# A change to a kernel

A Trainium2 kernel in raw Bass. Each change is traced through the code before it is run; then its result is given, and at the end why.

## The inputs

From the reference program:

~~~python
kernel_name = 'mk_vit_tower_cls_d1_tok_img768_r4_acf3f7'
~~~

The reference program's inputs, by name, type and shape:

~~~text
x: float32 [64, 3, 224, 224]
cls_tok: float32 [1, 1, 192]
L0_tok_ln_gamma: float32 [3840]
L0_tok_ln_beta: float32 [3840]
L0_tok_W: float32 [3840, 192]
L0_tok_b: float32 [192]
L0_attn_W_qkv: float32 [192, 576]
L0_attn_b_qkv: float32 [576]
L0_attn_W_out: float32 [192, 192]
L0_attn_b_out: float32 [192]
L0_ffn_switch_w: float32 [192, 8]
L0_ffn_switch_b: float32 [8]
L0_ffn_w1: float32 [8, 192, 768]
L0_ffn_b1: float32 [8, 768]
L0_ffn_w2: float32 [8, 768, 192]
L0_ffn_b2: float32 [8, 192]
~~~

## The kernel

This version passes the check below. Parts that the changes do not touch are left out, as marked.

~~~python
from contextlib import ExitStack
import concourse.bass as bass
from concourse import mybir
F32, F16, U32 = mybir.dt.float32, mybir.dt.float16, mybir.dt.uint32
ALU, ACT, AX = mybir.AluOpType, mybir.ActivationFunctionType, mybir.AxisListType
P = 128
IMAGES, SIDE, PATCH, CH = 64, 14, 16, 3
PATCHES = SIDE * SIDE
TOK = PATCHES + 1
REST = PATCHES - P
D, HEADS, HD = 192, 12, 16
TERMS = PATCH * PATCH * CH * 5
KP, KT, SHIFTS = 121, 8, 5
GT = 256
EXPERTS, FF = 8, 768
NTOK = IMAGES * TOK
CAP = int(1.25 * NTOK / EXPERTS)
# ... lines 18 to 25 stand in the diff
REGION = (NTOK // P + 3) * P
DUMMY = EXPERTS * REGION
# ... lines 28 to 30 left out
C_ID, C_TRI, C_COS, C_SIN, C_MULT, C_TOKN, C_VALID, C_FAR, C_SLOT, C_IOTA, C_SQUARE, C_CENTRE = 0, 128, 256, 1024, 1792, 1793, 1795, 1797, 1799, 1807, 1815, 1816
# ... lines 32 to 51 left out
def wait(eng, sem, value):
    if not (isinstance(value, int) and value <= 0):
        eng.wait_ge(sem, value)
def build(nc, xt, wraw, graw, braw, tokb, cls, wqkv, bqkv, wout, bout, wsw, bsw, w1, b1, w2, b2, consts, consts3, out):
    ctx = ExitStack()
    with ctx:
        sb = lambda name, shape, dt=F32: area.enter_context(nc.sbuf_tensor(name, shape, dt))
        area = ctx
        S = Sems(nc, ctx)
        hp = nc.dram_tensor("hp", (IMAGES * PATCHES, D), F32).ap()
        cst = sb("cst", [P, N_CONST])
        ident = cst[:, C_ID:C_ID + P]
        idh = sb("idh", [P, P], F16)
        oneh = sb("oneh", [P, P], F16)
        pall = sb("pall", [P, 2, 2, IMAGES])
        ps = ctx.enter_context(nc.psum_tensor("ps", [P, 8, 512], F32))
# ... lines 68 to 70 left out
        xss = sb("xss", [KP, GT])
# ... lines 72 to 75 left out
        ones = sb("ones", [P, P])
        wfs = sb("wfs", [KP, 2, KT, D + 1], F16)
        xs = sb("xs", [KP, 2, KT, GT], F16)
# ... lines 79 to 82 left out
        hx = sb("hx", [P, 2, 2, D])
        hr = sb("hr", [P, 2, 2, D])
# ... lines 85 to 100 stand in the diff
        qk = sb("qk", [P, 2, 2 * D])
        qks = sb("qks", [P, 2, 2, 2 * HEADS, 4, HD], F16)
        kms = sb("kms", [P, 2, 6, 2, 256], F16)
        qt = sb("qt", [P, 6, 256], F16)
        q2t = sb("q2t", [P, 6, 256], F16)
        va = sb("va", [P, 2, 2, HEADS, 32])
        pt = sb("pt", [P, 2, HEADS, TOK])
# ... lines 108 to 115 left out
        oh = sb("oh", [P, 2, 2, EXPERTS], F16)
        cum = sb("cum", [P, 2, 2, EXPERTS], F16)
# ... lines 118 to 121 left out
        tokn = sb("tokn", [P, 2])
        records = nc.dram_tensor("records", (DUMMY + PT, REC), F32).ap()
# ... lines 124 to 129 stand in the diff
        onef = sb("onef", [P, P])
        prow = sb("prow", [IMAGES, 2, TOK])
        cols = {n: sb(n, [P, 1]) for n in ("cnt", "n_e", "ntile", "end", "start", "vrow", "lo", "stepc", "cand", "took", "below", "room", "lim", "cutc")}
# ... lines 133 to 186 left out
        def _(sp):
            sp.dma_start(wr[:, :, :, :], wraw).then_inc(S["w_in"], 16)
            sp.dma_start(gb[:, 0, :, :], graw).then_inc(S["g_in"], 16)
            sp.dma_start(gb[:, 1, :, :], braw).then_inc(S["b_in"], 16)
# ... lines 191 to 202 stand in the diff
                    sp.dma_start(a[REST:REST + 1, q, 1, :], cls).then_inc(S["cls_in"], 16)
            def image_in(s, p, half):
                (a, b, m, c, d), (on_a, on_b, on_m, on_c, on_d) = images_of(s)
# ... lines 206 to 212 left out
                if on_a:
# ... lines 214 to 216 left out
                    sp.dma_start(hp[bass.ds(PATCHES * a + P, REST), :], hx[0:REST, p, 1, :]).then_inc(S[f"hp_out{p}"], 16)
                if on_c:
                    sp.wait_ge(S[f"hp_out{1 - p}"], 32 * (half if p else half - 1))
                    carried(sp)
                    wait(sp, S["h2"], c - 1)
                    carried(sp)
                    sp.dma_start(hr[:, 1 - p, 0, :], hp[bass.ds(PATCHES * c, P), :]).then_inc(S[f"hr_in{1 - p}"], 16)
                    sp.dma_start(hr[0:REST, 1 - p, 1, :], hp[bass.ds(PATCHES * c + P, REST), :]).then_inc(S[f"hr_in{1 - p}"], 16)
            run_images(sp, image_in)
# ... lines 226 to 253 stand in the diff
                        wait(pool, S["embed"], 4 * (s + 1))
                        at = slice(KT // 2, KT)
                        pool.tensor_tensor(xs[:, 1, at, 0:PATCHES], xb[:, 1 - p, at, 0:PATCHES], xs[:, 0, at, 0:PATCHES], ALU.subtract).then_inc(S["xs_lo1"], 1)
                def pixels():
                    if embeds(s):
# ... lines 259 to 261 left out
                        pool.tensor_tensor(part(0), part(0), part(KT // 2), ALU.add).then_inc(S["sqh"], 1)
# ... lines 263 to 266 left out
                def rstd_0():
                    if embeds(s):
                        pool.wait_ge(S["var"], s + 2)
                        pool.tensor_tensor(xst[:, 1 - p, 3, :], xst[:, 1 - p, 2, :], mhalf[:, :], ALU.pow).then_inc(S["rstd"], 1)
                def no_maxima():
                    if on_b:
                        wait(pool, S["q2_ps"], 2 * (b - 1))
                        carried(pool)
                        pool.memset(qks[:, 1 - p, :, 0:HEADS, 3, 0:2], 0.0).then_inc(S["m_zero"], 1)
                def numbers():
# ... lines 277 to 279 left out
                        pool.tensor_copy(rec[:, p, :, REC - 1].bitcast(U32), tokn[:, :]).then_inc(S["tok"], 1)
                        pool.wait_ge(S["tok"], 2 * d + 1)
                        carried(pool)
                        pool.tensor_scalar(tokn[:, :], tokn[:, :], float(TOK), None, ALU.add).then_inc(S["tok"], 1)
# ... lines 284 to 289 left out
                        pool.tensor_tensor(rec[:, p, :, D + 1], mve[:, 1, :], mhalf[:, :], ALU.pow).then_inc(S["ln2_rstd"], 1)
                        pool.tensor_copy(rec[:, p, :, D], mv[:, 1, :, 0]).then_inc(S["rec_m"], 1)
                def rstd_1():
                    if on_a:
                        pool.wait_ge(S["ln1_mv"], 2 * (a + 1))
                        carried(pool)
                        pool.tensor_scalar(mve[:, 0, :], mv[:, 0, :, 1], EPS, None, ALU.add).then_inc(S["ln1_var"], 1)
                        pool.wait_ge(S["ln1_var"], a + 1)
                        pool.tensor_tensor(rstd1[:, :], mve[:, 0, :], mhalf[:, :], ALU.pow).then_inc(S["ln1_rstd"], 1)
# ... lines 299 to 302 left out
                def rotated_low(t):
                    if on_b:
                        pool.wait_ge(S["qk_hi"], 2 * b + t + 1)
                        src = qk[:, t, :].rearrange("p (w h r) -> p w h r", w=2, r=HD)
# ... lines 307 to 310 left out
                def counted():
                    if on_d:
                        pool.wait_ge(S["route"], 12 * d + 6)
                        wait(pool, S["prefix"], d)
                        pool.tensor_tensor(cum[:, p, 1, :], cum[:, p, 0, :], oh[:, p, 0, :], ALU.add).then_inc(S["cum"], 1)
                        pool.wait_ge(S["cum"], 2 * d + 1)
                        pool.tensor_tensor(cum[:, 1 - p, 0, :], cum[:, p, 1, :], oh[:, p, 1, :], ALU.add).then_inc(S["cum"], 1)
# ... lines 318 to 323 left out
                def scattered():
                    if on_d:
                        pool.wait_ge(S["route"], 12 * d + 8)
                        pool.wait_ge(S["route"], 12 * d + 12)
                        pool.wait_ge(S["tok"], 2 * d + 1)
                        pool.wait_ge(S["rec_m"], d + 1)
                        pool.wait_ge(S["ln2_rstd"], d + 1)
                        carried(pool)
# ... lines 332 to 351 stand in the diff
        @block.scalar
        def _(act):
            act.wait_ge(S["mem"], 1)
            def step(s, p, half):
                (a, b, m, c, d), (on_a, on_b, on_m, on_c, on_d) = images_of(s)
                def pixels_high():
                    if embeds(s):
                        act.wait_ge(S[f"x_in{1 - p}"], 16 * (half + p + 1))
                        wait(act, S["embed"], 4 * (s + 1))
                        act.activation(xs[:, 0, :, 0:PATCHES], xb[:, 1 - p, :, 0:PATCHES], ACT.Copy).then_inc(S["xs_hi"], 1)
                def square():
                    if embeds(s):
# ... lines 364 to 380 stand in the diff
                        act.wait_ge(S["st_ps"], 12 * c + u + 1)
                        wait(act, S["ctx_ps"], 3 * (c - 1) + g // 2 + 1)
                        act.activation(pt[:, kt, 2 * g:2 * g + 2, :].rearrange("p c n -> p (c n)"), ps[:, 2 + u % 2, 0:2 * TOK],
                                       ACT.Exp, scale=HD ** -0.5).then_inc(S["exp"], 1)
                def context(g):
                    if on_c:
                        act.wait_ge(S["ctx_ps"], 3 * c + g + 1)
                        wait(act, S["ct_ps"], 2 * c)
                        act.activation(ctxt[:, g, 0:TOK], ps[:, 5, 0:TOK], ACT.Copy).then_inc(S["ctx_cp"], 1)
                def keys(u):
                    if on_m:
                        act.wait_ge(S["k_ps"], 2 * m + u + 1)
                        wait(act, S["st_ps"], 12 * (m - 1))
                        act.activation(kms[0:64, p, 3 * u:3 * u + 3, 0, 0:TOK], half6[0:64, 0:3, 0:TOK], ACT.Copy).then_inc(S["k_cpa"], 1)
                def values():
                    if on_m:
                        act.wait_ge(S["v_ps"], m + 1)
                        wait(act, S["ctx_ps"], 3 * (m - 1))
                        act.activation(va[:, p, :, :, 0:HD], ps[:, 4, 0:2 * D].rearrange("p (t h r) -> p t h r", t=2, r=HD),
                                       ACT.Copy).then_inc(S["v_cp"], 1)
                def rotated(t):
                    if on_b:
                        wait(act, S["q2_ps"], 2 * (b - 1))
                        act.wait_ge(S["rope"], 2 * b + t + 1)
                        act.activation(qks[:, 1 - p, t, :, 0, :], qk[:, t, :].rearrange("p (h r) -> p h r", r=HD), ACT.Copy).then_inc(S["qk_hi"], 1)
                def again(t):
                    if on_b:
                        wait(act, S["q2_ps"], 2 * (b - 1))
                        act.wait_ge(S["rope"], 2 * b + t + 1)
                        for w in range(2):
                            act.activation(qks[:, 1 - p, t, HEADS * w:HEADS * (w + 1), 2 - w, :],
                                           qk[:, t, D * w:D * (w + 1)].rearrange("p (h r) -> p h r", r=HD), ACT.Copy).then_inc(S["qk_hi2"], 1)
                def chances():
                    if on_d:
                        act.wait_ge(S["route"], 12 * d + 2)
                        act.activation(le[:, :, :], ld[:, :, :], ACT.Exp).then_inc(S["le"], 1)
                def maxima_high():
                    if on_m:
                        act.wait_ge(S["s_max"], 12 * (m + 1))
                        act.wait_ge(S["q_ps"], 2 * (m + 1))
# ... lines 421 to 455 stand in the diff
        def _(pe):
# ... lines 457 to 459 left out
            for k in range(n):
                last = pe.matmul(ps[:, 6, 0:D], gb[:, 1, k // SHIFTS, k % SHIFTS:k % SHIFTS + 1].broadcast_to([KP, P]),
                                 wr[:, k // SHIFTS, k % SHIFTS, :], start=(k == 0), stop=(k == n - 1))
            last.then_inc(S["bw"], 1)
            pe.wait_ge(S["wf"], KT)
            pe.wait_ge(S["ones"], 2)
            pe.wait_ge(S["c_in"], 16)
# ... lines 467 to 491 stand in the diff
                def embed(i):
                    if embeds(s):
                        t, half_k = i // 2, i % 2
                        if i == 0:
                            wait(pe, S["ho"], 2 * (s + 1))
                            wait(pe, S["t1_cp"], s + 1)
                        if i < 2:
                            pe.wait_ge(S[f"xs_lo{i}"], s + 2)
                        for k in range(KT // 2 * half_k, KT // 2 * (half_k + 1)):
                            for j, (a, w) in enumerate(((0, 0), (0, 1), (1, 0))):
                                last = pe.matmul(ps[:, 6, t * 256:t * 256 + D + 1], xs[:, a, k, t * P:(t + 1) * P], wfs[:, w, k, :],
                                                 start=(k == 0 and j == 0), stop=(k == KT - 1 and j == 2))
                        last.then_inc(S["embed"], 1)
                def squares():
                    if embeds(s):
                        pe.wait_ge(S["sqs"], s + 2)
                        for t in range(2):
                            pe.matmul(ps[:, 6, t * 256 + D + 1:t * 256 + D + 2], xss[:, t * P:(t + 1) * P], cst[0:KP, C_SQUARE:C_SQUARE + 1],
                                      start=True, stop=True).then_inc(S["acc"], 1)
                def queries2(u):
# ... lines 512 to 518 left out
                def scores_t(u):
                    if on_c:
# ... lines 521 to 523 left out
                        for i in range(2):
                            last = pe.matmul(ps[:, 2 + u % 2, i * TOK:(i + 1) * TOK], kms[:, 1 - p, g, i, kt * P:(kt + 1) * P],
                                             q2t[:, g, 0:TOK], start=True, stop=True)
                        last.then_inc(S["st_ps"], 1)
                def weighted(g):
                    if on_c:
# ... lines 530 to 535 left out
                        for kt in range(2):
                            n = P if kt == 0 else TOK - P
                            for i in range(4):
                                last = pe.matmul(ps[32 * i:32 * i + 32, 5, 0:TOK], va[0:n, 1 - p, kt, 4 * g + i, :], pt[0:n, kt, 4 * g + i, :],
                                                 start=(kt == 0), stop=(kt == 1), tile_position=(0, 32 * i))
                        last.then_inc(S["ctx_ps"], 1)
                def context(u):
                    if on_c:
                        pe.wait_ge(S["ctx_cp"], 3 * (c + 1))
                        if u == 1:
                            pe.wait_ge(S["cn"], 2 * c + 1)
                        for g in range(3):
                            last = pe.transpose(ps[:, 5, g * P:(g + 1) * P], ctxt[:, g, u * P:(u + 1) * P], ident)
# ... lines 549 to 563 stand in the diff
                        pe.wait_ge(S["t1_cp"], m + 1)
# ... lines 565 to 571 stand in the diff
                        if u == 0:
# ... lines 573 to 575 left out
                            pe.wait_ge(S["t1_cp"], upto(s))
                            pe.wait_ge(S["ho"], 2 * upto(s + 1))
# ... lines 578 to 581 left out
                def queries(u):
# ... lines 583 to 589 left out
                def maxima(u):
                    if on_m:
                        q, g = u // 6, u % 6
                        pe.wait_ge(S["q_cp"], 2 * m + (1 if u < 3 else 2))
                        wait(pe, S["s_max"], 12 * m + u - 1)
                        pe.matmul(ps[:, u % 2, 0:2 * TOK], qt[:, g, q * P:(q + 1) * P], kms[:, p, g, :, 0:TOK], start=True, stop=True).then_inc(S["s_ps"], 1)
                def project(t):
                    if on_b:
                        pe.wait_ge(S["t1_cp"], b + 1)
                        if t == 0:
                            wait(pe, S["v_cp"], b)
# ... lines 601 to 618 stand in the diff
                        pe.wait_ge(S["rope_b"], 2 * upto(d + 4))
# ... lines 620 to 626 stand in the diff
                        pe.wait_ge(S["route"], 12 * d + 6)
                        pe.wait_ge(S["route"], 12 * d + 2)
                        pe.wait_ge(S["cum"], 2 * d + 1)
                        for t in range(2):
                            o = ps[:, 4, 256 + t * EXPERTS:256 + (t + 1) * EXPERTS]
                            pe.matmul(o, trih[:, :], oh[:, p, t, :], start=True, stop=False)
# ... lines 633 to 684 stand in the diff
        @block.vector
        def _(dve):
            dve.memset(wstage[:, 2, :], 0.0).then_inc(S["wz"], 1)
            dve.memset(ones[:, :], 1.0).then_inc(S["ones"], 1)
# ... lines 689 to 697 left out
            dve.tensor_copy(wf[:, :, D], cst[0:KP, C_MULT:C_MULT + 1].broadcast_to([KP, KT])).then_inc(S["ones"], 1)
# ... lines 699 to 704 left out
            dve.tensor_scalar(wfs[:, 0, :, :], wf[:, :, :], SCALE, None, ALU.mult).then_inc(S["ones"], 1)
            dve.wait_ge(S["ones"], 3)
            dve.scalar_tensor_tensor(out=wfs[:, 1, :, :], in0=wf[:, :, :], scalar=SCALE, in1=wfs[:, 0, :, :],
                                     op0=ALU.mult, op1=ALU.subtract).then_inc(S["ones"], 1)
            dve.wait_ge(S["bw"], 1)
            dve.wait_ge(S["tb_in"], 16)
            dve.tensor_tensor(brow[:, :], ps[:, 6, 0:D], brow0[:, :], ALU.add).then_inc(S["rows"], 1)
# ... lines 712 to 718 stand in the diff
            dve.wait_ge(S["wst"], 5)
            dve.tensor_tensor(wst[:, 1, :], wstage[:, 0, :], wst[:, 0, :], ALU.subtract).then_inc(S["wst"], 1)
            dve.tensor_tensor(wst[0:64, 3, :], wstage[0:64, 1, :], wst[0:64, 2, :], ALU.subtract).then_inc(S["wst"], 1)
# ... lines 722 to 727 stand in the diff
                def __init__(self, x, i, n, name):
                    self.x, self.i, self.n, self.name = x, i, n, name
                def sums(self):
# ... lines 731 to 737 left out
            def step(s, p, half):
# ... lines 739 to 742 left out
                one = xst[:, 1 - p, :, :]
                n0 = s + 1
                def pixels_low():
                    if embeds(s):
                        dve.wait_ge(S["xs_hi"], s + 2)
                        wait(dve, S["embed"], 4 * (s + 1) - 1)
                        at = slice(0, KT // 2)
                        dve.tensor_tensor(xs[:, 1, at, 0:PATCHES], xb[:, 1 - p, at, 0:PATCHES], xs[:, 0, at, 0:PATCHES], ALU.subtract).then_inc(S["xs_lo0"], 1)
                def moments():
                    if embeds(s):
                        dve.wait_ge(S["acc"], 2 * (n0 + 1))
                        dve.tensor_copy(one[:, 0:2, :], acc[:, :, D:D + 2].rearrange("p t c -> p c t")).then_inc(S["stat"], 1)
                def mean_squared():
                    if embeds(s):
                        dve.wait_ge(S["stat"], 2 * n0 + 1)
                        dve.scalar_tensor_tensor(out=one[:, 2, :], in0=one[:, 0, :], scalar=1.0 / TERMS ** 2, in1=one[:, 0, :],
                                                 op0=ALU.mult, op1=ALU.mult).then_inc(S["stat"], 1)
                def variance0():
                    if embeds(s):
                        dve.wait_ge(S["stat"], 2 * n0 + 2)
                        dve.scalar_tensor_tensor(out=one[:, 2, :], in0=one[:, 1, :], scalar=EPS * SCALE ** 2, in1=one[:, 2, :],
                                                 op0=ALU.add, op1=ALU.subtract).then_inc(S["var"], 1)
# ... lines 765 to 771 left out
                def queries(u, second):
                    if on_c if second else on_m:
                        n, sem, dst = (c, "q2", q2t) if second else (m, "q", qt)
                        dve.wait_ge(S[sem + "_ps"], 2 * n + u + 1)
                        wait(dve, S["st_ps" if second else "s_ps"], 12 * n)
                        dve.tensor_copy(dst[:, 3 * u:3 * u + 3, 0:TOK], (half7 if second else half6)[:, 0:3, 0:TOK]).then_inc(S[sem + "_cp"], 1)
                def keys(u):
                    if on_m:
                        dve.wait_ge(S["k_ps"], 2 * m + u + 1)
                        wait(dve, S["st_ps"], 12 * (m - 1))
                        dve.tensor_copy(kms[64:P, p, 3 * u:3 * u + 3, 1, 0:TOK], half6[64:P, 0:3, 0:TOK]).then_inc(S["k_cpd"], 1)
                def largest(u):
# ... lines 784 to 789 left out
                def rotate(t):
# ... lines 791 to 796 left out
                def rotated(t):
                    if on_b:
# ... lines 799 to 802 left out
                        dve.tensor_tensor(qk[:, t, :], ra[:, t, :], rb[:, t, :], ALU.add).then_inc(S["rope"], 1)
                tok = ps[:, 5, 0:3 * P].rearrange("p (h r) -> p h r", r=32)
                def sums(u):
                    if on_c:
                        dve.wait_ge(S["ct_ps"], 2 * c + u + 1)
                        dve.reciprocal(rc[:, u, :], tok[:, :, HD]).then_inc(S["den"], 1)
# ... lines 809 to 826 stand in the diff
                        wait(dve, S["le"], d)
                        dve.tensor_tensor(ld[:, :, :], lg, wide(lmx[:, :]), ALU.subtract).then_inc(S["route"], 1)
                    elif n == 2:
                        dve.wait_ge(S["route"], 12 * d + 2)
                        dve.scalar_tensor_tensor(out=c8[:, :, :], in0=ld[:, :, :], scalar=0.0, in1=iota, op0=ALU.is_equal, op1=ALU.mult).then_inc(S["route"], 1)
                    elif n == 3:
                        dve.wait_ge(S["route"], 12 * d + 3)
                        dve.tensor_reduce(lsum[:, :], c8[:, :, :], AX.X, ALU.max).then_inc(S["route"], 1)
# ... lines 835 to 837 left out
                        dve.tensor_tensor(code[:, 1, :], lsum[:, :], code[:, 0, :], ALU.mult).then_inc(S["route"], 1)
# ... lines 839 to 841 left out
                        dve.tensor_tensor(oh[:, p, :, :], iota, wide(code[:, 1, :]), ALU.is_equal).then_inc(S["route"], 1)
                    elif n == 6:
                        dve.wait_ge(S["le"], d + 1)
                        dve.tensor_reduce(lmx[:, :], le[:, :, :], AX.X, ALU.add).then_inc(S["route"], 1)
# ... lines 846 to 854 left out
                        dve.tensor_tensor(sl2[:, :, :], sl[:, :, :], oh[:, p, :, :], ALU.mult).then_inc(S["route"], 1)
                    elif n == 10:
                        dve.wait_ge(S["route"], 12 * d + 10)
                        dve.tensor_reduce(slot[:, :], sl2[:, :, :], AX.X, ALU.add).then_inc(S["route"], 1)
                    elif n == 11:
                        dve.wait_ge(S["route"], 12 * d + 11)
                        dve.tensor_tensor(idx[:, p, :], slot[:, :], cst[:, C_FAR:C_FAR + 2], ALU.add).then_inc(S["route"], 1)
                def sums1():
                    if on_a:
                        dve.wait_ge(S["ho"], 2 * (a + 1))
                        norm1.sums()
# ... lines 866 to 878 stand in the diff
                        dve.wait_ge(S[f"hr_in{p}"], 32 * (half - 1))
                        wait(dve, S[f"sc_done{p}"], 32 * (half - 2))
                        dve.tensor_tensor(rec[:, p, :, 0:D], ps[:, 5, 0:2 * D].rearrange("p (t d) -> p t d", t=2), hr[:, p, :, :], ALU.add).then_inc(S["h2"], 1)
                def sums2():
                    if on_d:
                        dve.wait_ge(S["h2"], d + 1)
                        wait(dve, S["rec_m"], d)
                        norm2.sums()
# ... lines 887 to 944 stand in the diff
                route(11)
# ... lines 946 to 1003 left out
        def _(pool):
# ... lines 1005 to 1046 left out
            def step(s, p, r, q):
                if within(s, 0):
                    two = lambda i: small[:, p, 2 * i:2 * i + 2]
                    prob, number = xr[:, r, :, D + 2], xr[:, r, :, REC - 1].bitcast(U32)
                    threshold, last = small[:, p, 0:1], small[:, p, 1:2]
# ... lines 1052 to 1097 left out
                def high(i):
                    act.wait_ge(S["hf"], 3 * (s - 2) + 1 + i)
                    wait(act, S["y_ps"], s - 3)
                    act.activation(hh[:, p, 2 * PT * i:2 * PT * (i + 1)], hf[:, p, 2 * PT * i:2 * PT * (i + 1)], ACT.Copy).then_inc(S["hh"], 1)
# ... lines 1102 to 1226 left out
            dve.tensor_copy(C["end"], ps[:, 3, 1:2]).then_inc(S["plan"], 1)
# ... lines 1228 to 1264 left out
            dve.tensor_scalar(ended[:, :], iota, C["end"], first, ALU.is_lt, ALU.mult).then_inc(S["plan"], 1)
# ... lines 1266 to 1287 left out
                def low(i):
                    dve.wait_ge(S["hh"], 3 * (s - 2) + 1 + i)
                    wait(dve, S["y_ps"], s - 3)
                    c = slice(2 * PT * i, 2 * PT * (i + 1))
                    dve.tensor_tensor(hl[:, p, c], hf[:, p, c], hh[:, p, c], ALU.subtract).then_inc(S["hl"], 1)
# ... lines 1293 to 1347 left out
    xt, wr, gr, br, mult = lay_out(np.asarray(x), np.asarray(L0_tok_ln_gamma), np.asarray(L0_tok_ln_beta), np.asarray(L0_tok_W))
# ... lines 1349 to 1371 left out
    rows, mult = [], np.zeros(KP, np.float32)
# ... lines 1373 to 1383 left out
    rows, mult = layout()
# ... lines 1385 to 1420 left out
~~~

## The check

Each version is built for the chip and then run in the instruction-level simulator with its race detector on. The run must end, and the outputs must be finite and agree with the reference within bounds. A version can fail by a data race, a semaphore race, a deadlock, NaN or inf, wrong values, a read of memory that it has not written, or a refusal by the build. The simulator fills memory that was never written with NaN and refuses most reads of bytes that still belong to an earlier tile.

## Change 1, to the kernel above

~~~diff
--- before.py
+++ after.py
@@ -18,8 +18,9 @@
 REC = 196
 EPS = 1e-5
 SCALE = 64.0
-NW = 3 * D + D + EXPERTS
-W_OUT, W_SW = 3 * D, 4 * D
+NW = 3 * D
+NF = D + EXPERTS
+REST2 = REST + 2
 FAR = float(1 << 22)
 PT = 2 * P
 PAIRS = (NTOK + EXPERTS * (PT - 1)) // PT
@@ -85,16 +86,19 @@
         rec = sb("rec", [P, 2, 2, REC])
         wstage = sb("wstage", [P, 3, NW])
         wst = sb("wst", [P, 4, NW], F16)
-        st = {n: sb(n, [P, 2, 2, 256], F16) for n in ("s1", "s2", "s3")}
-        tt = {n: sb(n, [P, 1 + (n == "t1"), 4, 256], F16) for n in ("t1", "t2", "t3")}
+        s1 = sb("s1", [P, 2, 2, 256], F16)
+        t1 = sb("t1", [P, 2, 4, 256], F16)
+        t2 = sb("t2", [P, 2, 256])
+        t3 = sb("t3", [P, 2, 256])
         trih = sb("trih", [P, P], F16)
         mvs = sb("mvs", [P, 2, 2, 6])
         mv = sb("mv", [P, 2, 2, 2])
         mve = sb("mve", [P, 2, 2])
         rstd1 = sb("rstd1", [P, 2])
-        hn = sb("hn", [P, 2, D])
-        xn = sb("xn", [P, 2, D])
-        cn = sb("cn", [P, 2, D])
+        wf32 = sb("wf32", [P, 2, NF])
+        bsb = sb("bsb", [P, EXPERTS])
+        lgs = sb("lgs", [P, 2, EXPERTS])
+        cn = sb("cn", [P, 2, D + 1])
         rc = sb("rc", [P, 2, HEADS])
         ra = sb("ra", [P, 2, 2 * D])
         rb = sb("rb", [P, 2, 2 * D])
@@ -124,6 +128,7 @@
         pflat = nc.dram_tensor("pflat", (2, IMAGES, TOK), F32).ap()
         half6 = ps[:, 6, :].bitcast(F16).rearrange("p (s c) -> p s c", c=256)
         half7 = ps[:, 7, :].bitcast(F16).rearrange("p (s c) -> p s c", c=256)
+        full7 = ps[:, 7, :].rearrange("p (s c) -> p s c", c=256)
         early.close()
         area = ctx
         c3 = sb("c3", [P, N_CONST3])
@@ -191,12 +196,16 @@
             sp.dma_start(cst[:, :], consts).then_inc(S["c_in"], 16)
             sp.dma_start(brow0[:, :], tokb.partition_broadcast(P)).then_inc(S["tb_in"], 16)
             sp.wait_ge(S["wz"], 1)
-            for c, n, w, b in ((0, 3 * D, wqkv, bqkv), (W_OUT, D, wout, bout), (W_SW, EXPERTS, wsw, bsw)):
-                sp.dma_start(wstage[:, 0, c:c + n], w[0:P, :]).then_inc(S["ws_in"], 16)
-                for r in (0, 64):
-                    sp.dma_start(wstage[r:r + 64, 1, c:c + n], w[P:D, :]).then_inc(S["ws_in"], 16)
-                for r in (64, 96):
-                    sp.dma_start(wstage[r:r + 1, 2, c:c + n], b.rearrange("(a n) -> a n", a=1)).then_inc(S["ws_in"], 16)
+            sp.dma_start(wstage[:, 0, :], wqkv[0:P, :]).then_inc(S["ws_in"], 16)
+            for r in (0, 64):
+                sp.dma_start(wstage[r:r + 64, 1, :], wqkv[P:D, :]).then_inc(S["ws_in"], 16)
+            for r in (64, 96):
+                sp.dma_start(wstage[r:r + 1, 2, :], bqkv.rearrange("(a n) -> a n", a=1)).then_inc(S["ws_in"], 16)
+            for c, n, w in ((0, D, wout), (D, EXPERTS, wsw)):
+                sp.dma_start(wf32[:, 0, c:c + n], w[0:P, :]).then_inc(S["wf_in"], 16)
+                sp.dma_start(wf32[0:64, 1, c:c + n], w[P:D, :]).then_inc(S["wf_in"], 16)
+            sp.dma_start(wf32[64:65, 1, 0:D], bout.rearrange("(a n) -> a n", a=1)).then_inc(S["wf_in"], 16)
+            sp.dma_start(bsb[:, :], bsw.rearrange("(a n) -> a n", a=1).partition_broadcast(P)).then_inc(S["wf_in"], 16)
             sp.wait_ge(S["mem"], 1)
             for q in range(2):
                 for a in (hx, hr):
@@ -226,28 +235,22 @@
         @block.gpsimd
         def _(pool):
             pool.memset(mhalf[:, :], -0.5).then_inc(S["zero"], 1)
-            for a in (hx, hr, qks, kms, qt, va, *st.values(), *tt.values(), cum, xs, xss):
+            for a in (hx, hr, qks, kms, qt, va, s1, t1, t2, t3, cum, xs, xss):
                 pool.memset(a.ap() if hasattr(a, "ap") and callable(a.ap) else a, 0.0).then_inc(S["zero"], 1)
-            pool.wait_ge(S["zero"], 16)
-            for a in st.values():
-                pool.memset(a[:, :, 0, D:256:32], 1.0).then_inc(S["one"], 1)
+            pool.wait_ge(S["zero"], 14)
+            pool.memset(s1[:, :, 0, D:256:32], 1.0).then_inc(S["one"], 1)
+            pool.memset(cn[:, :, D:D + 1].rearrange("p t c -> p (t c)"), 1.0).then_inc(S["one"], 1)
             pool.memset(qks[:, :, :, HEADS:, 3, 0:2].rearrange("p a t h r -> p (a t) h r"), -1.0).then_inc(S["one"], 1)
             pool.memset(va[:, :, :, :, HD:HD + 1].rearrange("p a t h r -> p (a t) h r"), 1.0).then_inc(S["one"], 1)
             pool.memset(ctxt[:, :, :], 1.0).then_inc(S["one"], 1)
             pool.memset(oneh[:, :], 1.0).then_inc(S["one"], 1)
             pool.wait_ge(S["c_in"], 16)
             pool.tensor_copy(tokn[:, :], cst[:, C_TOKN:C_TOKN + 2]).then_inc(S["one"], 1)
-            pool.wait_ge(S["one"], 8)
+            pool.wait_ge(S["one"], 7)
             pool.drain().then_inc(S["mem"], 1)
             pool.wait_ge(S["wst"], 6)
             def step(s, p, half):
                 (a, b, m, c, d), (on_a, on_b, on_m, on_c, on_d) = images_of(s)
-                def low(on, name, x, n, src, rows):
-                    if on:
-                        wait(pool, S[name + "_ps"], n)
-                        pool.wait_ge(S[rows], 2 * (n + 1))
-                        pool.wait_ge(S[x + "_hi"], 2 * (n + 1))
-                        pool.tensor_tensor(st[x][:, :, 1, 0:D], src[:, :, :], st[x][:, :, 0, 0:D], ALU.subtract).then_inc(S[x + "_lo"], 1)
                 def pixels_low():
                     if embeds(s):
                         pool.wait_ge(S["xs_hi"], s + 2)
@@ -332,20 +335,17 @@
                         for t in range(2):
                             pool.indirect_dma_start(records, bass.IndirectOffsetOnAxis(ap=idx[:, p, t:t + 1], axis=0), rec[:, p, t, :],
                                                     None, bounds_check=EXPERTS * REGION - 1, oob_is_err=False).then_inc(S[f"sc_done{p}"], 16)
+                pixels_low()
+                rstd_1()
                 rstd_2()
-                rstd_1()
-                pixels_low()
-                low(on_d, "t3", "s3", d, xn, "xn")
-                low(on_a, "t1", "s1", a, hn, "ln1_hn")
+                numbers()
+                no_maxima()
                 pixels()
                 rotated_low(0)
-                low(on_c, "t2", "s2", c, cn, "cn")
-                numbers()
-                no_maxima()
+                counted()
                 rotated_low(1)
-                counted()
+                rstd_0()
                 maxima_low()
-                rstd_0()
                 noted()
                 scattered()
             run_images(pool, step)
@@ -364,17 +364,30 @@
                         act.wait_ge(S[f"x_in{1 - p}"], 16 * (half + p + 1))
                         wait(act, S["sqs"], s + 1)
                         act.activation(xsq[:, :, 0:PATCHES], xb[:, 1 - p, :, 0:PATCHES], ACT.Square).then_inc(S["sq"], 1)
-                def high(on, name, x, n, src, rows):
-                    if on:
-                        act.wait_ge(S[rows], 2 * (n + 1))
-                        wait(act, S[name + "_ps"], n)
-                        act.activation(st[x][:, :, 0, 0:D], src[:, :, :], ACT.Copy).then_inc(S[x + "_hi"], 1)
-                        act.activation(st[x][:, :, 1, D:256], src[:, :, P:D], ACT.Copy).then_inc(S[x + "_hi"], 1)
-                def turned(on, name, n, q, half, used, times):
-                    if on:
-                        act.wait_ge(S[name + "_ps"], n + 1)
-                        wait(act, S[used], times)
-                        act.activation(tt[name][:, q, :, 0:TOK], half[:, :, 0:TOK], ACT.Copy).then_inc(S[name + "_cp"], 1)
+                def scaled_high():
+                    if on_a:
+                        act.wait_ge(S["ln1_rstd"], a + 1)
+                        act.wait_ge(S["ho"], 2 * (a + 1))
+                        wait(act, S["t1_ps"], a)
+                        for t in range(2):
+                            act.activation(s1[:, t, 0, 0:D], hx[:, p, t, :], ACT.Copy, scale=rstd1[:, t:t + 1]).then_inc(S["s1_hi"], 1)
+                        act.wait_ge(S["s1_hi"], 3 * a + 2)
+                        act.activation(s1[:, :, 1, D:256], s1[:, :, 0, P:D], ACT.Copy).then_inc(S["s1_hi"], 1)
+                def arrived():
+                    if on_a:
+                        act.wait_ge(S["t1_ps"], a + 1)
+                        wait(act, S["v_ps"], a - 1)
+                        act.activation(t1[:, p, :, 0:TOK], half6[:, :, 0:TOK], ACT.Copy).then_inc(S["t1_cp"], 1)
+                def turned():
+                    if on_d:
+                        act.wait_ge(S["t3_ps"], d + 1)
+                        wait(act, S["lg_ps"], d)
+                        act.activation(t3[:, :, 0:TOK], full7[:, :, 0:TOK], ACT.Copy).then_inc(S["t3_cp"], 1)
+                def context_turned():
+                    if on_c:
+                        act.wait_ge(S["t2_ps"], c + 1)
+                        wait(act, S["wo_ps"], c)
+                        act.activation(t2[:, :, 0:TOK], full7[:, :, 0:TOK], ACT.Copy).then_inc(S["t2_cp"], 1)
                 def exps(u):
                     if on_c:
                         g, kt = u // 2, u % 2
@@ -421,35 +434,33 @@
                         act.activation(qks[:, p, :, 0:HEADS, 3, 0], mx[:, :, :], ACT.Copy).then_inc(S["m_hi"], 1)
                 square()
                 pixels_high()
+                keys(0)
                 values()
-                keys(0)
                 exps(0)
                 exps(1)
+                keys(1)
                 exps(2)
                 exps(3)
-                keys(1)
                 exps(4)
                 exps(5)
-                context(0)
                 exps(6)
                 exps(7)
-                high(on_d, "t3", "s3", d, xn, "xn")
-                high(on_a, "t1", "s1", a, hn, "ln1_hn")
+                context(0)
                 exps(8)
                 exps(9)
+                scaled_high()
+                context(1)
                 exps(10)
-                context(1)
                 exps(11)
-                turned(on_d, "t3", d, 0, half7, "lg_ps", d)
                 context(2)
-                turned(on_a, "t1", a, p, half6, "v_ps", a - 1)
+                arrived()
                 rotated(0)
+                turned()
                 again(0)
-                high(on_c, "t2", "s2", c, cn, "cn")
                 rotated(1)
+                again(1)
                 chances()
-                again(1)
-                turned(on_c, "t2", c, 0, half7, "wo_ps", c)
+                context_turned()
                 maxima_high()
             run_images(act, step)
         @block.tensor
@@ -467,25 +478,30 @@
             for k in range(KT):
                 last = pe.matmul(ps[:, 7, 0:D], ones[0:KP, :], wf[:, k, 0:D], start=(k == 0), stop=(k == KT - 1))
             last.then_inc(S["gs"], 1)
+            pe.wait_ge(S["ws_in"], 16 * 5)
+            pe.wait_ge(S["wf_in"], 16 * 6)
+            sums = [(ps[:, 0, 0:288], wstage, 0, 288), (ps[:, 1, 0:288], wstage, 288, 576), (ps[:, 2, 0:EXPERTS], wf32, D, NF)]
+            for o, w, c, e in sums:
+                pe.matmul(o, ones[:, :], w[:, 0, c:e], start=True, stop=False)
+                pe.matmul(o, ones[0:64, :], w[0:64, 1, c:e], start=False, stop=True).then_inc(S["wsum"], 1)
             pe.wait_ge(S["mem"], 1)
             pe.wait_ge(S["wst"], 9)
             pe.wait_ge(S["ones"], 4)
             pe.wait_ge(S["rows"], 1)
-            def turn(name, half):
-                a = st[name]
-                for t in range(2):
-                    for c, src in enumerate((a[:, t, 0, 0:P], a[:, t, 1, 0:P], a[:, t, 1, P:256], a[:, t, 0, P:256])):
-                        last = pe.transpose(half[:, c, t * P:(t + 1) * P], src, idh[:, :])
+            def turn_full(x, end):
+                for t, n in enumerate((P, REST2)):
+                    pe.transpose(full7[:, 0, t * P:t * P + n], x[0:n, t, 0:P], ident[0:n, 0:n])
+                    last = pe.transpose(full7[0:end - P, 1, t * P:t * P + n], x[0:n, t, P:end], ident[0:n, 0:n])
                 return last
-            def stacked(o, x, q, t, c, n):
+            def stacked(o, q, t, c, n):
                 for i, (a, w) in enumerate(((0, 0), (0, 1), (1, 0), (2, 2), (3, 3))):
-                    last = pe.matmul(o, tt[x][:, q, a, t * P:(t + 1) * P], wst[:, w, c:c + n], start=(i == 0), stop=(i == 4))
+                    last = pe.matmul(o, t1[:, q, a, t * P:(t + 1) * P], wst[:, w, c:c + n], start=(i == 0), stop=(i == 4))
                 return last
             def pairs(q, w, u, half):
                 for i in range(3):
                     h = HEADS * w + 2 * (3 * u + i)
-                    for t in range(2):
-                        last = pe.transpose(half[:, i, t * P:(t + 1) * P], qks[:, q, t, h:h + 2, :, :].rearrange("p h s r -> p (h s r)"), idh[:, :])
+                    for t, n in enumerate((P, REST2)):
+                        last = pe.transpose(half[:, i, t * P:t * P + n], qks[0:n, q, t, h:h + 2, :, :].rearrange("p h s r -> p (h s r)"), idh[0:n, 0:n])
                 return last
             def step(s, p, half):
                 (a, b, m, c, d), (on_a, on_b, on_m, on_c, on_d) = images_of(s)
@@ -549,15 +565,17 @@
                         last.then_inc(S["ct_ps"], 1)
                 def context_turned():
                     if on_c:
-                        pe.wait_ge(S["s2_lo"], c + 1)
+                        pe.wait_ge(S["cn"], 2 * (c + 1))
                         wait(pe, S["t3_cp"], c)
-                        turn("s2", half7).then_inc(S["t2_ps"], 1)
+                        turn_full(cn, D + 1).then_inc(S["t2_ps"], 1)
                 def context_out():
                     if on_c:
                         pe.wait_ge(S["t2_cp"], c + 1)
                         pe.wait_ge(S["cn"], 2 * (c + 1))
                         for t in range(2):
-                            last = stacked(ps[:, 5, t * D:(t + 1) * D], "t2", 0, t, W_OUT, D)
+                            o = ps[:, 5, t * D:(t + 1) * D]
+                            pe.matmul(o, t2[:, 0, t * P:(t + 1) * P], wf32[:, 0, 0:D], start=True, stop=False)
+                            last = pe.matmul(o, t2[0:65, 1, t * P:(t + 1) * P], wf32[0:65, 1, 0:D], start=False, stop=True)
                         last.then_inc(S["wo_ps"], 1)
                 def values():
                     if on_m:
@@ -565,7 +583,7 @@
                         pe.wait_ge(S["rope_b"], 2 * (m + 1))
                         wait(pe, S["route"], 12 * d - 3)
                         for t in range(2):
-                            last = stacked(ps[:, 4, t * D:(t + 1) * D], "t1", p, t, 2 * D, D)
+                            last = stacked(ps[:, 4, t * D:(t + 1) * D], p, t, 2 * D, D)
                         last.then_inc(S["v_ps"], 1)
                 def keys(u):
                     if on_m:
@@ -601,18 +619,22 @@
                             wait(pe, S["route"], 12 * d - 3)
                         else:
                             pe.wait_ge(S["rope_b"], 2 * b + 1)
-                        stacked(ps[:, 4, 0:2 * D], "t1", 1 - p, t, 0, 2 * D).then_inc(S["qk_ps"], 1)
+                        stacked(ps[:, 4, 0:2 * D], 1 - p, t, 0, 2 * D).then_inc(S["qk_ps"], 1)
                 def arrive():
                     if on_a:
-                        pe.wait_ge(S["s1_lo"], a + 1)
+                        pe.wait_ge(S["s1_lo"], 2 * (a + 1))
+                        pe.wait_ge(S["s1_hi"], 3 * (a + 1))
                         wait(pe, S["q_cp"], 2 * (a - 1))
-                        turn("s1", half6).then_inc(S["t1_ps"], 1)
+                        for t, n in enumerate((P, REST2)):
+                            for c, src in enumerate((s1[0:n, t, 0, 0:P], s1[0:n, t, 1, 0:P], s1[0:n, t, 1, P:256], s1[0:n, t, 0, P:256])):
+                                last = pe.transpose(half6[:, c, t * P:t * P + n], src, idh[0:n, 0:n])
+                        last.then_inc(S["t1_ps"], 1)
                 def turned():
                     if on_d:
-                        pe.wait_ge(S["s3_lo"], d + 1)
+                        pe.wait_ge(S["h2"], d + 1)
                         pe.wait_ge(S["q2_cp"], 2 * upto(d + 2))
                         pe.wait_ge(S["t2_cp"], d + 1)
-                        turn("s3", half7).then_inc(S["t3_ps"], 1)
+                        turn_full(rec[:, p, :, :], D).then_inc(S["t3_ps"], 1)
                 def logits():
                     if on_d:
                         pe.wait_ge(S["t3_cp"], d + 1)
@@ -620,7 +642,9 @@
                         pe.wait_ge(S["v_cp"], upto(d + 3))
                         wait(pe, S["route"], 12 * d - 3)
                         for t in range(2):
-                            last = stacked(ps[:, 4, t * EXPERTS:(t + 1) * EXPERTS], "t3", 0, t, W_SW, EXPERTS)
+                            o = ps[:, 4, t * EXPERTS:(t + 1) * EXPERTS]
+                            pe.matmul(o, t3[:, 0, t * P:(t + 1) * P], wf32[:, 0, D:NF], start=True, stop=False)
+                            last = pe.matmul(o, t3[0:64, 1, t * P:(t + 1) * P], wf32[0:64, 1, D:NF], start=False, stop=True)
                         last.then_inc(S["lg_ps"], 1)
                 def prefix():
                     if on_d:
@@ -633,52 +657,52 @@
                             last = pe.matmul(o, oneh[:, :], cum[:, p, t, :], start=False, stop=True)
                         last.then_inc(S["prefix"], 1)
                 queries2(0)
+                keys(0)
                 values()
-                keys(0)
                 scores_t(0)
                 scores_t(1)
-                queries2(1)
                 keys(1)
+                project(0)
                 scores_t(2)
                 scores_t(3)
-                project(0)
+                queries2(1)
+                queries(0)
                 scores_t(4)
                 scores_t(5)
                 weighted(0)
                 scores_t(6)
-                queries(0)
+                maxima(0)
                 scores_t(7)
-                project(1)
-                maxima(0)
+                queries(1)
+                maxima(1)
                 scores_t(8)
-                maxima(1)
-                queries(1)
+                maxima(2)
                 scores_t(9)
                 weighted(1)
                 scores_t(10)
-                turned()
                 scores_t(11)
-                maxima(2)
+                maxima(3)
+                maxima(4)
+                project(1)
+                weighted(2)
                 arrive()
-                maxima(3)
-                weighted(2)
-                logits()
-                maxima(4)
-                context(0)
                 maxima(5)
                 maxima(6)
+                context(0)
+                turned()
                 embed(0)
                 context(1)
                 maxima(7)
                 embed(1)
                 maxima(8)
+                logits()
+                embed(2)
                 maxima(9)
-                embed(2)
+                embed(3)
+                squares()
                 maxima(10)
                 context_turned()
                 maxima(11)
-                embed(3)
-                squares()
                 prefix()
                 context_out()
             run_images(pe, step)
@@ -712,7 +736,14 @@
             dve.wait_ge(S["rows"], 1)
             dve.tensor_copy(idh[:, :], ident).then_inc(S["wst"], 1)
             dve.tensor_copy(trih[:, :], cst[:, C_TRI:C_TRI + P]).then_inc(S["wst"], 1)
-            dve.wait_ge(S["ws_in"], 16 * 15)
+            dve.memset(ps[:, 7, :], 0.0).then_inc(S["rows"], 1)
+            dve.wait_ge(S["ws_in"], 16 * 5)
+            for n, (o, w, c, e) in enumerate(((ps[:, 0, 0:288], wstage, 0, 288), (ps[:, 1, 0:288], wstage, 288, 576), (ps[:, 2, 0:EXPERTS], wf32, D, NF))):
+                dve.wait_ge(S["wsum"], n + 1)
+                for r, k in ((P, 0), (64 if n == 2 else P, 1)):
+                    dve.scalar_tensor_tensor(out=w[0:r, k, c:e], in0=o[0:r, :], scalar=-1.0 / D, in1=w[0:r, k, c:e], op0=ALU.mult,
+                                             op1=ALU.add).then_inc(S["wcent"], 1)
+            dve.wait_ge(S["wcent"], 6)
             dve.tensor_copy(wst[:, 0, :], wstage[:, 0, :]).then_inc(S["wst"], 1)
             dve.tensor_copy(wst[:, 2, :], wstage[:, 1, :]).then_inc(S["wst"], 1)
             dve.tensor_copy(wst[64:P, 3, :], wstage[64:P, 2, :]).then_inc(S["wst"], 1)
@@ -722,6 +753,7 @@
             dve.tensor_tensor(wst[96:P, 3, :], wstage[96:P, 2, :], wst[96:P, 3, :], ALU.subtract).then_inc(S["wst"], 1)
             dve.wait_ge(S["mem"], 1)
             dve.wait_ge(S["cls_in"], 64)
+            dve.wait_ge(S["wf_in"], 16 * 6)
             dve.wait_ge(S["wst"], 8)
             dve.tensor_copy(code[:, 0, :], cst[:, C_VALID:C_VALID + 2]).then_inc(S["wst"], 1)
             class Norm:
@@ -809,18 +841,24 @@
                 def divided(u):
                     if on_c:
                         dve.wait_ge(S["den"], 2 * c + u + 1)
-                        wait(dve, S["s2_hi"], 2 * c)
-                        wait(dve, S["s2_lo"], c)
-                        dve.tensor_tensor(cn[:, u, :].rearrange("p (h r) -> p h r", r=HD), tok[:, :, 0:HD],
+                        wait(dve, S["t2_ps"], c)
+                        dve.tensor_tensor(cn[:, u, 0:D].rearrange("p (h r) -> p h r", r=HD), tok[:, :, 0:HD],
                                           rc[:, u, :].unsqueeze(2).broadcast_to([P, HEADS, HD]), ALU.mult).then_inc(S["cn"], 1)
-                lg = ps[:, 4, 0:2 * EXPERTS].rearrange("p (t e) -> p t e", t=2)
+                lg = lgs[:, :, :]
                 iota = cst[:, C_IOTA:C_IOTA + EXPERTS].unsqueeze(1).broadcast_to([P, 2, EXPERTS])
                 wide = lambda x: x.unsqueeze(2).broadcast_to([P, 2, EXPERTS])
+                def logits():
+                    if on_d:
+                        dve.wait_ge(S["lg_ps"], d + 1)
+                        dve.wait_ge(S["ln2_rstd"], d + 1)
+                        for t in range(2):
+                            dve.scalar_tensor_tensor(out=lgs[:, t, :], in0=ps[:, 4, t * EXPERTS:(t + 1) * EXPERTS], scalar=rec[:, p, t, D + 1:D + 2],
+                                                     in1=bsb[:, :], op0=ALU.mult, op1=ALU.add).then_inc(S["lgs"], 1)
                 def route(n):
                     if not on_d:
                         return
                     if n == 0:
-                        dve.wait_ge(S["lg_ps"], d + 1)
+                        dve.wait_ge(S["lgs"], 2 * (d + 1))
                         dve.tensor_reduce(lmx[:, :], lg, AX.X, ALU.max).then_inc(S["route"], 1)
                     elif n == 1:
                         dve.wait_ge(S["route"], 12 * d + 1)
@@ -866,13 +904,13 @@
                 def mean1():
                     if on_a:
                         norm1.mean()
-                def normal1():
+                def scaled_low():
                     if on_a:
-                        dve.wait_ge(S["ln1_rstd"], a + 1)
-                        wait(dve, S["s1_hi"], 2 * a)
-                        wait(dve, S["s1_lo"], a)
+                        wait(dve, S["t1_ps"], a)
                         for t in range(2):
-                            dve.tensor_scalar(hn[:, t, :], hx[:, p, t, :], mv[:, 0, t, 0:1], rstd1[:, t:t + 1], ALU.subtract, ALU.mult).then_inc(S["ln1_hn"], 1)
+                            dve.wait_ge(S["s1_hi"], 3 * a + 1 + t)
+                            dve.scalar_tensor_tensor(out=s1[:, t, 1, 0:D], in0=hx[:, p, t, :], scalar=rstd1[:, t:t + 1], in1=s1[:, t, 0, 0:D],
+                                                     op0=ALU.mult, op1=ALU.subtract).then_inc(S["s1_lo"], 1)
                 def added():
                     if on_d:
                         dve.wait_ge(S["wo_ps"], d + 1)
@@ -887,58 +925,51 @@
                 def mean2():
                     if on_d:
                         norm2.mean()
-                def normal2():
-                    if on_d:
-                        dve.wait_ge(S["ln2_rstd"], d + 1)
-                        wait(dve, S["s3_hi"], 2 * d)
-                        wait(dve, S["s3_lo"], d)
-                        for t in range(2):
-                            dve.tensor_scalar(xn[:, t, :], rec[:, p, t, 0:D], mv[:, 1, t, 0:1], rec[:, p, t, D + 1:D + 2], ALU.subtract, ALU.mult).then_inc(S["xn"], 1)
                 queries(0, True)
+                keys(0)
+                sums1()
                 added()
-                keys(0)
-                sums2()
-                sums1()
-                mean2()
                 mean1()
                 keys(1)
+                rotate(0)
                 queries(1, True)
-                rotate(0)
-                normal2()
                 queries(0, False)
-                normal1()
-                rotate(1)
+                sums2()
                 largest(0)
+                mean2()
                 largest(1)
                 queries(1, False)
-                pixels_low()
                 largest(2)
+                scaled_low()
+                rotated(0)
                 largest(3)
                 largest(4)
+                pixels_low()
+                rotate(1)
                 sums(0)
-                rotated(0)
                 divided(0)
                 largest(5)
                 largest(6)
                 sums(1)
                 divided(1)
                 largest(7)
+                rotated(1)
+                largest(8)
+                largest(9)
+                logits()
                 route(0)
-                rotated(1)
                 route(1)
-                largest(8)
                 route(2)
-                largest(9)
                 route(3)
+                route(4)
+                moments()
+                route(5)
+                mean_squared()
+                route(6)
+                variance0()
                 largest(10)
+                route(7)
                 largest(11)
-                route(4)
-                route(5)
-                route(6)
-                route(7)
-                moments()
-                mean_squared()
-                variance0()
                 route(8)
                 route(9)
                 route(10)
~~~

### Trace

Step 1. Hunks in order.
- Constants: NW 776 to 576, NF = 200, REST2 = 70.
- Buffers: `st`/`tt` become s1, t1, t2, t3 (t2, t3 fp32). hn and xn go; wf32, bsb, lgs come; cn gains a column.
- `full7` is an fp32 view of bank 7.
- SP: semaphores ws_in and wf_in.
- Pool: counts for zero and one, `low` removed, calls reordered.
- ACT: scaled_high, arrived, turned, context_turned, new order.
- PE: sums into banks 0 to 2, turn_full, 70-row transposes, fp32 products, new order.
- DVE: memset of bank 7, centring, scaled_low, logits, new order.

Step 2. Setup counts. zero: mhalf 1, six buffers hx to va, s1, t1, t2, t3, then cum, xs, xss = 14, matching `wait_ge(S["zero"], 14)`. one: s1, cn, qks, va, ctxt, oneh, tokn = 7, matching. ws_in: 1+2+2 = 5. wf_in: 4+1+1 = 6. wsum: 3. wcent: 3x2 = 6. All agree.

Step 3. Space. wstage shrinks by 2400 bytes, wst by 1600, st to s1 by 4096, hn and xn by 3072. wf32 adds 1600, cn 8, bsb 32, lgs 64. The total falls.

Step 4. Does centring replace the mean subtraction? PE sums wstage slots 0 (128 rows) and 1 (64 rows) with ones, and DVE adds -1/D times the sum to both slots. That covers all 192 rows, and the duplicate rows 64 to 127 of slot 1 are centred too. Slot 2 (bias) stays. For wf32 only columns D:NF are centred, with r = 64 in slot 1; wout is left alone, as is right. DVE waits wsum n+1, set by the last matmul that reads that range. wst copies wait wcent 6, and PE waits wst 9 before logits, so wf32 is final.

Step 5. Bank 7 memset. The matmul for `gs` writes ps[:, 7, 0:D]; its reader is in left-out lines. The passing wfs comes from wf on DVE, and the gs wait is not printed. PE's first later writes to bank 7 follow wst 9, which DVE issues after the memset. The Trainium skill gives the VectorE queue as strict FIFO. The extra rows increment leaves `wait_ge(S["rows"], 1)` met by the brow add first.

Step 6. scaled_high. For a=0: s1_hi goes 1, 2, ACT waits 2, then 3. For a=5: 16, 17, wait 17, then 18. The tail copy puts high columns 128:192 in slot 1 at 192:256. DVE waits 3a+1+t per t and writes the low part into 0:D; s1_lo ends at 2(a+1), and arrive waits both. The ones at columns 192 and 224 of slot 0 land on rows 64 and 96 of the fourth transpose, facing the bias rows. Both writers wait t1_ps a, closing the overwrite.

Step 7. Is rstd1 overwritten early? Pool writes image a after ln1_mv 2(a+1), which DVE issues after scaled_low(a-1), itself behind both s1_hi of a-1. mv[:, 0] is protected too: ACT waited ln1_rstd, and DVE waited s1_hi. For mv[:, 1], DVE logits waits ln2_rstd and sums2 waits rec_m.

Step 8. turn_full. cn: end 193, rows 0:65 of full7 slot 1; t=1 has 70 rows, filling columns 128:198, and TOK 197 is read. Row 64 is the ones column. ACT also reads rows 65 to 127 of slot 1, left by queries2 as fp16 pairs or by the memset. Those bytes are written, and a finite fp16 upper half cannot form an fp32 exponent of all ones. Products use only t2[0:65] and t3[0:64]. Columns from 197 hold zeros from the pool memset.

Step 9. 70-row fp16 transposes. The Trainium skill says a 2-byte transpose writes slots in pairs; 70 is even, each run starts at an even slot, and 128+70 covers 197. All those source rows have been zeroed or written.

Step 10. Reuse. cn waits t2_ps c; t2 waits wo_ps c; t3 waits lg_ps d; t1 waits v_ps a-1. rec[p] is read by PE turned; DVE's later added for d+2 follows DVE logits(d), which waits lg_ps. The fp32 lgs is written and read on DVE with the wait lgs 2(d+1).

Step 11. Bank 7 order within a step (c=d+1): queries2, turned (q2_cp, t2_cp d+1), then context_turned (t3_cp c). In the first c step no d exists, but cn 2(c+1) follows DVE's q2 copies in queue order. Bank 4: logits are read into lgs before route(5), and prefix waits route 12d+6. Bank 5: added precedes wo reuse; the wait in weighted is left out.

Step 12. Deadlock in the new orders. maxima(u) needs largest(u-2), since it waits 12m+u-1. DVE scaled_low waits for ACT after exps(9), which needs scores_t(9), behind maxima(2), needing largest(0); largest(0) comes before. largest(2) needs maxima(2), also before scores_t(9). exps(8) follows context(0), needing weighted(0), whose printed predecessors are scores 0 to 5. arrive needs scaled_low only. rotate(1) needs project(1), after maxima(4), needing largest(2). sums(0) needs context(0), after maxima(6), needing largest(4), which precedes it. sums(1) needs embed(0), needing pixels_low and t1_cp; both precede.

Step 13. Later part. DVE logits needs PE logits, which needs t3_cp (ACT after rotated(0)) and rope_b from rotate(1): present. moments before largest(10) needs squares, which PE issues before maxima(10); squares needs pool pixels, ahead of rotated_low(0). route(6) needs chances, after again(1), needing rotated(1), which precedes. maxima(11) needs largest(9), so prefix is reached even if a hidden route(7) waits on it. Pool counted needs route(5) only. No cycle appears.

Step 14. Operand forms. ACT Copy with a [P,1] scale is an ordinary pointer scale. `bsw.rearrange(...).partition_broadcast(P)` broadcasts a [1, 8] view into [P, 8]; whether the result has an extra unit dimension is not shown, nor whether a DMA would mind. The cn memset merges a unit dimension with stride 193, a valid single-step pattern. Neither is an error on the printed lines.

Step 15. Weighing. No fault is established. The riskiest new access is the read of all 128 partitions of full7, closed by `dve.memset(ps[:, 7, :], 0.0)` and the narrow products. Remaining doubts are the build's handling of the broadcast shape and hidden waits. The forecast is a pass.

Verdict before the run: it passes the check (chance of passing: 73 in 100).

### Result

The version passed the check.

## Why change 1 passed

A near version deadlocked:

~~~text
DeadlockException: Deadlock detected!
simulate(): machine quiescent with 16 timeline(s) still parked — deadlock:
  core 0 I-1173: parked on SemWait { wait: SyncWait { sync_type: semaphore, id: 159, ant_name: Some("st_ps"), wait_mode: sem_ge_imm, wait_value: Some(10), wait_reg: None }, receive_overhead_ns: 8 }
  core 0 I-132: parked on SemWait { wait: SyncWait { sync_type: semaphore, id: 116, ant_name: Some("ho"), wait_mode: sem_ge_imm, wait_value: Some(10), wait_reg: None }, receive_overhead_ns: 0 }
[cut]
~~~

From that version to this one:

~~~diff
--- before.py
+++ after.py
@@ -936,5 +936,4 @@
                 queries(0, False)
                 sums2()
-                scaled_low()
                 largest(0)
                 mean2()
@@ -942,4 +941,5 @@
                 queries(1, False)
                 largest(2)
+                scaled_low()
                 rotated(0)
                 largest(3)
~~~

The change hangs most easily at `scaled_low`. In DVE's in-order queue it waits `s1_hi` at `3 * a + 1 + t`. ACT makes those increments in `scaled_high`, which stands after `exps(9)`. `exps(9)` waits `S["st_ps"], 12 * c + u + 1`, which is 10 for c = 0, so it needs PE's `scores_t(9)`. PE reaches that only after `maxima(2)`, which waits `S["s_max"], 12 * m + u - 1`, that is 12m + 1, met by DVE's `largest(0)`.

Here `scaled_low()` follows `largest(2)`, so `largest(0)` has already run and the chain ends. The near version puts `scaled_low()` before `largest(0)`. DVE then waits on ACT, ACT on PE, and PE on a DVE instruction queued behind the wait.

Its message fits: I-1173 is parked on `st_ps` with `wait_value: Some(10)`, most likely ACT's `exps(9)` at c = 0. The PE and DVE waits are not among the uncut lines, so their part is read from the code. The park on `ho` at 10 is likely a consequence. The rule is the code's own waits plus in-order issue; the Trainium skill's PSUM page calls the ScalarE and VectorE queues strict FIFO and has matmuls start in program order.

On a chip. No chip run of this version is shown, and a pass in the simulator leaves that open.

The trace in hindsight. The forecast was right. Step 12 decided it: it followed `scaled_low` through `exps(9)`, `scores_t(9)` and `maxima(2)` to `largest(0)`, the exact cycle of the near version.

Step 12 has a false detail: "whose printed predecessors are scores 0 to 5". `project(0)`, `queries2(1)` and `queries(0)` also stand before `weighted(0)`, along with the first calls. They close no cycle here. Its "arrive needs scaled_low only" is false too: `arrive` also waits `S["s1_hi"], 3 * (a + 1)` and `S["q_cp"], 2 * (a - 1)`, and stands behind `maxima(4)` and `weighted(2)`. In step 13, "Pool counted needs route(5) only" leaves out its wait `S["prefix"], d`, which the previous step's `prefix` meets.

Steps 5, 11 and 13 leaned partly on left-out lines: the reader of `gs`, the wait in `weighted`, and `route(7)`. The result settles for the simulator the broadcast shape doubted in step 14 and these hidden waits.

To carry over. When calls are reordered on several in-order queues, follow each moved wait through the producer's queue position and every wait ahead of it, and check that the chain never returns to an instruction queued behind the moved wait.
